# A change to a kernel

A Trainium2 kernel in raw Bass. Each change is traced through the code before it is run; then its result is given, and at the end why.

## The inputs

From the reference program:

~~~python
kernel_name = 'mk_conv_seq_d2_conv_nchw256_r4_4a30dc'
~~~

The reference program's inputs, by name, type and shape:

~~~text
x: float32 [8, 64, 32, 32]
L0_conv_ln1_scale: float32 [64]
L0_conv_ln1_bias: float32 [64]
L0_conv_w_qkv: float32 [64, 192]
L0_conv_b_qkv: float32 [192]
L0_conv_w_proj: float32 [64, 64]
L0_conv_b_proj: float32 [64]
L0_conv_rel_bias_table: float32 [225, 8]
L0_conv_ln2_scale: float32 [64]
L0_conv_ln2_bias: float32 [64]
L0_conv_w_mlp1: float32 [64, 256]
L0_conv_b_mlp1: float32 [256]
L0_conv_w_mlp2: float32 [256, 64]
L0_conv_b_mlp2: float32 [64]
L1_conv_pw1_w: float32 [64, 64]
L1_conv_pw1_b: float32 [64]
L1_conv_fc1_w: float32 [128, 64]
L1_conv_fc1_b: float32 [128]
L1_conv_fc2_w: float32 [64, 128]
L1_conv_fc2_b: float32 [64]
L1_conv_off_w: float32 [6, 64]
L1_conv_off_b: float32 [6]
L1_conv_dw3: float32 [64, 1, 3, 3]
L1_conv_dw5: float32 [64, 1, 5, 5]
L1_conv_dw7: float32 [64, 1, 7, 7]
L1_conv_pw_w: float32 [64, 192]
L1_conv_pw_b: float32 [64]
~~~

## The kernel

This version passes the check below. Parts that the changes do not touch are left out, as marked.

~~~python
import numpy as np
import concourse.bass as bass
from concourse import mybir
from contextlib import ExitStack
B, C, H, W = 8, 64, 32, 32
WS, NH, HD = 8, 8, 8
NB4 = B // 2
PIX = H * W
COLS = NB4 * PIX
G = 512
NG = COLS // G
NW = G // (WS * WS)
T = WS * WS
HIDDEN = 4 * C
KS = C // 2
KERNELS = (3, 5, 7)
# ... lines 17 to 28 stand in the diff
_p = np.arange(128)
_bh, _c = _p // C, _p % C
# ... lines 31 to 33 left out
    return r
def _valid():
# ... lines 36 to 46 stand in the diff
    "average": np.where(_bh[:, None] == _bh, 1.0 / C, 0),
    "sum_columns": (np.arange(32) >= 16)[None] & (_bh[:, None] == np.arange(32) % 16 // HD),
# ... lines 49 to 51 left out
    "earlier": np.arange(C) < (_p % KS)[:, None],
# ... lines 53 to 66 left out
    for name, size in sizes.items():
# ... lines 68 to 75 left out
def conv_seq_kernel(nc, d, out):
# ... lines 77 to 79 left out
    with ctx:
        attention_memory = ExitStack()
        def sb(name, shape, dt=F32, stack=ctx):
            return stack.enter_context(nc.sbuf_tensor(name, shape, dt))
        def sem(name):
            return ctx.enter_context(nc.semaphore(name))
# ... lines 86 to 96 left out
        vec = weight("vec")
        proj_w = weight("proj_w")
        mlp2_w = weight("mlp2_w").rearrange("p (f c) -> p f c", f=2)
        pw1_w, fc1_w, fc2_w, off_w = (weight(n) for n in ("pw1_w", "fc1_w", "fc2_w", "off_w"))
# ... lines 101 to 114 left out
        relu_out = square_logvar
# ... lines 116 to 137 left out
        rel_flipped, rel_high, rel_low = (normed2[:, 0, i * NH * T:(i + 1) * NH * T] for i in range(3))
        scratch = probs[:].rearrange("p w n -> p (w n)")
        raw = scratch[:, 0:NRAW]
        rel_raw = scratch[:, NRAW:NRAW + 2 * NH * PATCH].rearrange("p (n f h) -> p n f h", n=2, h=NH)
        rel_base, rel_whole = (scratch[:, NRAW + 2 * NH * PATCH + i * NH * T:NRAW + 2 * NH * PATCH + (i + 1) * NH * T] for i in range(2))
# ... lines 143 to 164 stand in the diff
                                ("score_rep", (SHIFTS, KS)), ("live", (3, n, NTAP)), ("score_row", (C,)), ("score_tanh", (C,)), ("below", (C,)), ("offset", (n, 6)),
                                ("gain", (n, 6)), ("shift", (n, 6)), ("pooled", (2, nb)), ("fc1_out", (n,)), ("score_col", (n,)), ("rank", (n,))):
                size = int(np.prod(shape))
                dims = " ".join("abc"[:len(shape)])
                out[name] = space[:, a0:a0 + size].rearrange(f"p ({dims}) -> p {dims}", **dict(zip("abc", shape)))
# ... lines 170 to 172 left out
        psum = ctx.enter_context(nc.psum_tensor("psum", [128, 8, 512], F32))
        NORM, MISC0, MISC1, MAX0, PROB0, PV = 0, 1, 2, 3, 5, 7
        VAR2_LAST = 2
        S = {n: sem(n) for n in (
            "zeroed", "k_blocks_zeroed", "k_blocks_set", "q_blocks_set", "k_heads_set", "q_heads_set0", "q_heads_set1", "v_set", "eps_set", "center_in", "consts_in", "x_first", "x_in0", "x_in1", "x_in2", "x_in3", "qkv_in", "raw_in", "weights_in", "rel_in0", "rel_in1",
            "pe_qkv_bias", "dv_qkv_bias", "qkv_ready", "pe_biases", "weights_ready", "dv_rel_flipped", "dv_rel_high", "dv_rel_low", "dv_center", "dv_scaled", "dv_high",
            "x_high", "ac_x1", "gauge_in0", "gauge_in1", "dv_gauge", "dv_rel_whole", "key_rows_set", "x_low", "square_low", "x1_low", "square2_low", "dv_whole2", "dv_high2",
            "pe_xc", "pe_var", "pe_q", "pe_k", "pe_v", "pe_max", "pe_maxt", "pe_scores", "pe_pv", "pe_proj", "pe_xc2", "pe_var2",
# ... lines 181 to 215 stand in the diff
            return psum[0:32, MAX0, 0:128] if s else psum[0:32, PV, 256:384]
        def max_bank(w):
            return psum[:, MAX_BANKS[w % len(MAX_BANKS)], :]
        def low_part(engine, whole, high, low):
            return engine.tensor_tensor(low, whole, high.bitcast(F32), ALU.subtract)
# ... lines 221 to 224 left out
        def low_of_x1(engine, c):
            engine.wait_ge(S["ac_x1"], c + 1)
            low_part(engine, x1[:, bass.ds(c * G, G)], parts[:, 0, :], parts[:, 1, :]).then_inc(S["x1_low"], 1)
        def low_of_square2(engine, c):
            engine.wait_ge(S["ac_sq2"], c + 1)
            low_part(engine, square2, parts[:, 0, :], parts[:, 1, :]).then_inc(S["square2_low"], 1)
        def low_of_square(engine):
            low_part(engine, square, parts[:, 0, :], parts[:, 1, :]).then_inc(S["square_low"], 1)
        def by_window(t):
            return t.rearrange("p (w t) -> p w t", t=T)
        def heads_of(half):
# ... lines 236 to 242 stand in the diff
            return t[:, half * (NH // 2):(half + 1) * (NH // 2), :]
        def not_in_half(half):
# ... lines 245 to 249 left out
        def send_gauge(engine, n, s):
# ... lines 251 to 253 left out
            else:
                engine.wait_ge(S["pe_scores"], NW * (n - 1) + (s + 1) * NW // 2)
# ... lines 256 to 266 left out
        block = ctx.enter_context(nc.Block())
        @block.sync
        def _(sp):
            def load_x(b4, columns, done):
                for bh in range(2):
                    sp.dma_start(x[bh * C:(bh + 1) * C, b4 * PIX + columns.start:b4 * PIX + columns.stop],
                                 d["x"][bh * NB4 + b4, :, columns]).then_inc(done, 16)
            load_x(0, slice(0, G), S["x_first"])
            sp.dma_start(consts[:, NFIRST:], d["consts"][:, NFIRST:]).then_inc(S["consts_in"], 16)
            side = 2 * WS - 1
            run = ((WS - 1) * side + WS) * NH
            def load_bias(n, name):
                src = bass.AP(d[name].tensor, d[name].offset, [[side * NH, WS], [NH, WS], [1, run]])
                for half in range(2):
                    rows = rel_raw[half * T:(half + 1) * T, n, :, :]
# ... lines 282 to 288 left out
            sp.dma_start(raw[:, nqkv:], d["raw"][:, nqkv:]).then_inc(S["raw_in"], 16)
            load_x(1, slice(0, PIX), S["x_in1"])
            def of_head(t, h):
                first = h // (NH // 2) * 64 + h % (NH // 2)
                return t[first:first + 64 - NH // 2 + 1:NH // 2]
            def spread_keys(n):
                sp.wait_ge(S["ac_k_high"], n + 1)
                if n == 0:
                    sp.wait_ge(S["k_heads_set"], 1)
                else:
                    sp.wait_ge(S["pe_max"], NW * n)
# ... lines 300 to 302 left out
            def spread_queries(n, half):
                if n == 0:
                    sp.wait_ge(S[f"q_heads_set{half}"], 1 + half)
                else:
                    sp.wait_ge(S["pe_scores"], NW * (n - 1) + (half + 1) * NW // 2)
                sp.wait_ge(S["dv_q_low"], n + 1)
# ... lines 309 to 316 left out
            for b4 in range(2, NB4):
                load_x(b4, slice(0, PIX), S[f"x_in{b4}"])
            for g in range(NG - 1):
                spread_queries(g + 1, 0)
                spread_queries(g + 1, 1)
                if g + 2 < NG:
# ... lines 323 to 342 stand in the diff
        @block.gpsimd
        def _(pool):
# ... lines 345 to 366 left out
            def key_blocks(n, par, s):
                pool.wait_ge(S["pe_scores"], NW * (n - 1) + (s + 1) * NW // 2)
# ... lines 369 to 372 left out
            def query_blocks(n, par):
                pool.wait_ge(S["ac_q_high"], n + 1)
                pool.wait_ge(S["pe_max"], NW * n)
# ... lines 376 to 378 left out
            def step(g, nxt, far, after, prev, par):
# ... lines 380 to 401 left out
            with pool.Fori(1, NG // 2 - 2) as i:
                step(2 * i, 2 * i + 1, 2 * i + 2, 2 * i + 3, 2 * i - 1, 0)
                step(2 * i + 1, 2 * i + 2, 2 * i + 3, 2 * i + 4, 2 * i, 1)
            step(NG - 4, NG - 3, NG - 2, NG - 1, NG - 5, 0)
            step(NG - 3, NG - 2, NG - 1, None, NG - 4, 1)
# ... lines 407 to 432 stand in the diff
            act.dma_start(vec, d["weights"][:, 0:_WAT["vec"][1]]).then_inc(S["qkv_in"], 16)
# ... lines 434 to 441 left out
            act.activation(v_blocks[:].rearrange("p a (b c) -> p (a b) c", c=32),
                           const("sum_columns").unsqueeze(1).to_broadcast([128, 2 * NW * NH, 32]), ACT.Copy).then_inc(S["v_set"], 1)
# ... lines 444 to 451 left out
            def inverse_deviation(n):
                act.wait_ge(S["pe_var"], n + 1)
                act.activation(logvar, psum[:, MISC0, :], ACT.Ln, bias=eps[:, 0:1]).then_inc(S["ac_log"], 1)
                act.wait_ge(S["ac_log"], n + 1)
                act.activation(rstd[:], logvar, ACT.Exp, scale=-0.5).then_inc(S["ac_rstd"], 1)
            def evacuate_k(n, par):
                act.wait_ge(S["pe_k"], n + 1)
                if not (isinstance(n, int) and n < 2):
                    act.wait_ge(S["k_heads_in"], 16 * NH * (n - 1))
# ... lines 461 to 463 left out
                act.activation(k_parts[:, par, :, 0, :], halves(psum[:, MISC1, :]), ACT.Identity, bias=qkv_bias[:, 1:2]).then_inc(S["ac_k_high"], 1)
# ... lines 465 to 506 left out
            def step(g, nxt, far, after, prev, par):
# ... lines 508 to 582 left out
            def gelu(n, par, blocks=range(4)):
                for m in blocks:
                    act.wait_ge(S["pe_mlp1"], 4 * n + m + 1)
                    act.activation(hidden[:, par, m, :], psum[:, HIDDEN0 + m, :], ACT.Gelu,
                                   bias=mlp1_bias[:, m % 2:m % 2 + 1]).then_inc(S["ac_gelu"], 1)
# ... lines 588 to 597 stand in the diff
                act.activation(mem["score_tanh"][0:n], mem["score_row"][0:n], ACT.Tanh, scale=0.5).then_inc(S["gate_act"], 1)
                act.wait_ge(S["gate_dve"], k * GATE_STEPS + 6)
                act.activation(mem["offset"], mem["offset"], ACT.Tanh).then_inc(S["gate_act"], 1)
                act.wait_ge(S["gate_act"], k * GATE_ACT + 2)
                act.activation(mem["gain"], mem["offset"], ACT.Tanh, scale=0.5).then_inc(S["gate_act"], 1)
                act.activation(mem["shift"], mem["offset"], ACT.Tanh).then_inc(S["gate_act"], 1)
            def even_high(u, bh):
# ... lines 605 to 617 stand in the diff
            evacuate_projection(NG - 1)
# ... lines 619 to 633 left out
            relu(3, 1, 1)
# ... lines 635 to 657 stand in the diff
                for part in range(2):
                    ins = pe.matmul(psum[:, bank, :], center_average[:, which, :], parts[:, part, :], start=part == 0, stop=part == 1)
# ... lines 660 to 672 left out
            def keys(n):
                pe.wait_ge(S["dv_normed"], n + 1)
                if not (isinstance(n, int) and n == 0):
                    pe.wait_ge(S["dv_max"], NW * (n - 1) + 6)
# ... lines 677 to 710 left out
            def scores(g, w):
# ... lines 712 to 722 left out
                bank = psum[:, PROB0 + w % 2, :]
# ... lines 724 to 729 left out
            def weighted_values(g, quad, par, nxt=None):
# ... lines 731 to 736 left out
                for p in range(4):
                    for hh in range(2):
                        for j in range(4):
                            w, head = 4 * quad + p, 4 * hh + j
                            at = (w * NH + head) * 32
                            column = (hh * 4 + p) * T
# ... lines 743 to 756 left out
            def variance2(c):
                pe.wait_ge(S["square2_low"], c + 1)
                bank = MISC0
                if isinstance(c, int) and c == NG - 1:
                    pe.wait_ge(S["ac_proj"], NG)
                    bank = VAR2_LAST
# ... lines 763 to 768 left out
            def step(g, nxt, far, prev, par):
# ... lines 770 to 843 left out
            def mlp1(n, blocks=range(4)):
                pe.wait_ge(S["dv_normed2"], 2 * n + 2)
                for m in blocks:
                    bh, f = m // 2, m % 2
                    if n > 0:
                        pe.wait_ge(S["ac_gelu"], 4 * n + m - 3)
# ... lines 850 to 852 left out
                    ins.then_inc(S["pe_mlp1"], 1)
            def mlp2(n, par):
                pe.wait_ge(S["ac_log2"], NG - 1)
                if n > 0:
                    pe.wait_ge(S["dv_x2"], n)
                for f in range(2):
                    for bh in range(2):
                        if f == 0:
                            pe.wait_ge(S["ac_gelu"], 4 * n + 2 * bh + 2)
# ... lines 862 to 864 left out
            def pointwise1(n, half):
                pe.wait_ge(S["dv_x2"], n + 1)
                if n == 1:
                    pe.wait_ge(S["ac_log2"], NG)
# ... lines 869 to 875 stand in the diff
                pe.matmul(psum[:, GATE, 8:8 + 6 * n], ones, mem["off_products"].rearrange("p b t -> p (b t)"), start=True, stop=True)
                pe.matmul(psum[:, GATE, 0:n], fc1_w, gaps[:, 0, 2 * GATES[k][0]:2 * GATES[k][0] + n], start=True,
                          stop=True).then_inc(S["gate_pe"], 1)
            def gate_scores(k):
                mem, n = gates[k], 2 * GATES[k][1]
                pe.wait_ge(S["gate_dve"], k * GATE_STEPS + 4)
                pe.matmul(psum[0:n, GATE, 64:64 + C], mem["fc1_out"], fc2_w, start=True, stop=True).then_inc(S["gate_pe"], 1)
            def gate_spread(k):
# ... lines 884 to 887 left out
                pe.matmul(psum[:, GATE, 0:n], mem["score_rep"][0:n], consts[0:n, a:a + n], start=True, stop=True).then_inc(S["gate_pe"], 1)
# ... lines 889 to 917 left out
            mlp2(6, 0)
# ... lines 919 to 955 stand in the diff
            gate_spread(2)
            low_passes(1, 0)
            high_passes(1, 1)
            low_passes(1, 1)
            with pe.Fori(2, NB4) as b4:
# ... lines 961 to 964 left out
        def _(dve):
# ... lines 966 to 980 left out
            dve.tensor_tensor(qkv_bias[:], psum[:, PV, 0:3], vec[:, 4:7], ALU.add).then_inc(S["dv_qkv_bias"], 1)
            dve.wait_ge(S["dv_qkv_bias"], 1)
            dve.tensor_scalar(q_bias[:], qkv_bias[:, 0:1], SCALE, None, ALU.mult).then_inc(S["qkv_ready"], 1)
            def other_weights():
                dve.wait_ge(S["raw_in"], 16)
                dve.wait_ge(S["pe_biases"], 1)
                dve.tensor_scalar(mlp1_raw, mlp1_raw, vec[:, 2:3], None, ALU.mult).then_inc(S["dv_scaled"], 1)
# ... lines 988 to 1011 left out
            def keys_bias():
                dve.wait_ge(S["rel_in0"], 32)
                rows = patches(0)
# ... lines 1015 to 1051 left out
            def divide_by_sums(g, quad):
# ... lines 1053 to 1057 left out
                for hh in range(2):
                    mine = slice(hh * blocks, (hh + 1) * blocks)
# ... lines 1060 to 1073 left out
            def add_mlp(n):
                dve.wait_ge(S["pe_mlp2"], n + 1)
                mine = x2[:, bass.ds(n * G, G)]
                dve.scalar_tensor_tensor(mine, psum[:, MLP, :], vec[:, 8:9], mine, ALU.add, ALU.add).then_inc(S["dv_x2"], 1)
# ... lines 1078 to 1088 left out
            def step(g, nxt, far, prev, older, par):
# ... lines 1090 to 1146 left out
                low_of_normed2(NG - 2, bh)
            add_mlp(1)
# ... lines 1149 to 1154 stand in the diff
                mem, (b0, nb) = gates[k], GATES[k]
                dve.wait_ge(S["zeroed"], NZERO)
                dve.wait_ge(S["dv_hsum"], 2 * (b0 + nb))
                dve.wait_ge(S["ac_relu"], 2 * (b0 + nb))
                for i, sums in enumerate((h_sum, r_sum)):
# ... lines 1160 to 1171 left out
                dve.tensor_tensor(mem["off_products"], gaps[:, 1, 2 * b0:2 * (b0 + nb)].unsqueeze(2).to_broadcast(full),
                                  off_w.unsqueeze(1).to_broadcast(full), ALU.mult).then_inc(S["gate_dve"], 1)
            def gate_hidden(k):
                mem, n = gates[k], 2 * GATES[k][1]
                dve.wait_ge(S["gate_pe"], k * GATE_PE + 1)
                dve.tensor_scalar(mem["fc1_out"], psum[:, GATE, 0:n], vec[:, 13:14], 0.0, ALU.add, ALU.max).then_inc(S["gate_dve"], 1)
            def gate_scores(k):
# ... lines 1179 to 1181 left out
                dve.tensor_tensor(row, psum[0:n, GATE, 64:64 + C], fc2_bias[0:n], ALU.add).then_inc(S["gate_dve"], 1)
                dve.tensor_tensor(mem["offset"], psum[:, GATE, 8:8 + 6 * n].rearrange("p (b t) -> p b t", t=6),
                                  off_bias.unsqueeze(1).to_broadcast([128, n, 6]), ALU.add).then_inc(S["gate_dve"], 1)
# ... lines 1185 to 1198 left out
            def gate_mask(k):
# ... lines 1200 to 1205 left out
                every = psum[:, GATE, 128:128 + n * C].rearrange("p (b c) -> p b c", c=C)
                dve.tensor_tensor(equal, every, col, ALU.is_equal).then_inc(S["gate_dve"], 1)
                dve.tensor_tensor(greater, every, col, ALU.is_gt)
                step_done(k, 13)
                dve.tensor_tensor(equal, equal, const("earlier").unsqueeze(1).to_broadcast([128, n, C]), ALU.mult).then_inc(S["gate_dve"], 1)
                step_done(k, 14)
                dve.tensor_tensor(greater, greater, equal, ALU.add).then_inc(S["gate_dve"], 1)
                step_done(k, 15)
                dve.tensor_reduce(mem["rank"], greater, AX.X, ALU.add).then_inc(S["gate_dve"], 1)
                step_done(k, 16)
                dve.tensor_scalar(mem["rank"], mem["rank"], float(KS), None, ALU.is_lt).then_inc(S["gate_dve"], 1)
            def gate_taps(k):
                mem, n = gates[k], 2 * GATES[k][1]
                mine = tap_w[:, :, 2 * GATES[k][0]:2 * GATES[k][0] + n, :]
                dve.wait_ge(S["gate_act"], k * GATE_ACT + 4)
                dve.tensor_scalar(mem["gain"], mem["gain"], 0.5, 1.5, ALU.mult, ALU.add).then_inc(S["gate_dve"], 1)
# ... lines 1222 to 1226 left out
                dve.tensor_tensor(mem["live"], const("valid").rearrange("p (m t) -> p m t", t=NTAP).unsqueeze(2).to_broadcast(full),
                                  mem["rank"].unsqueeze(1).unsqueeze(3).to_broadcast(full), ALU.mult).then_inc(S["gate_dve"], 1)
                step_done(k, 19)
                dve.tensor_tensor(mine, mine, by_kernel(mem["shift"], 1), ALU.add).then_inc(S["gate_dve"], 1)
                step_done(k, 21)
                dve.tensor_tensor(mine, mine, mem["live"], ALU.mult).then_inc(S["gate_dve"], 1)
                step_done(k, 22)
            def products(b4, bh):
                dve.tensor_tensor(taps_window(whole_w[:, bh], 2), *factors(b4, bh, 2), ALU.mult)
                dve.tensor_tensor(product5[:], *factors(b4, bh, 1), ALU.mult)
# ... lines 1237 to 1268 stand in the diff
            high_of_normed2(NG - 1)
            for bh in range(2):
# ... lines 1271 to 1286 left out
            pool_image(4, 2, 0)
            gate_means(1)
# ... lines 1289 to 1301 stand in the diff
            gate_taps(1)
            pool_image(7, 3, 1)
            gate_means(2)
            whole_weights(1, 0)
            gate_hidden(2)
            result(0, 0)
            low_weights(1, 0)
            whole_weights(1, 1)
            gate_scores(2)
            gate_spread(2)
            result(0, 1)
            low_weights(1, 1)
            gate_mask(2)
            gate_taps(2)
            for b4 in range(2, NB4):
                for bh in range(2):
                    whole_weights(b4, bh)
                    result(b4 - 1, bh)
                    low_weights(b4, bh)
            result(NB4 - 1, 0)
            result(NB4 - 1, 1)
def _pack(sizes, parts):
    at, n = _columns(sizes)
    packed = np.zeros((128, n), np.float32)
    for name, blocks in parts.items():
        for row, column, v in blocks:
            v = v.reshape(len(v), -1)
            packed[row:row + v.shape[0], at[name][0] + column:at[name][0] + column + v.shape[1]] = v
    return packed
def _layout(inputs):
    a = {k: np.asarray(v) for k, v in inputs.items()}
    L0, L1 = "L0_conv_", "L1_conv_"
    kernels = []
# ... lines 1335 to 1341 stand in the diff
    halves = (0, C)
    proj_rows = [(j * 32 + hh * 16 + bh * HD, bh * C, w_proj[(4 * hh + j) * HD:(4 * hh + j + 1) * HD])
# ... lines 1344 to 1349 left out
    vec = [(r, 0, by_channel) for r in halves] + [(hh * 64 + bh * 32, 4, qk_bias[hh]) for hh in range(2) for bh in range(2)] + [(0, 11, a[L0 + "b_mlp1"].reshape(2, 128).T), (0, 13, a[L1 + "fc1_b"].reshape(128, 1))]
# ... lines 1351 to 1388 left out
~~~

## The check

Each version is built for the chip and then run in the instruction-level simulator with its race detector on. The run must end, and the outputs must be finite and agree with the reference within bounds. A version can fail by a data race, a semaphore race, a deadlock, NaN or inf, wrong values, a read of memory that it has not written, or a refusal by the build. The simulator fills memory that was never written with NaN and refuses most reads of bytes that still belong to an earlier tile.

## Change 1, to the kernel above

~~~diff
--- before.py
+++ after.py
@@ -17,12 +17,24 @@
 TAP = 7
 PAD = TAP // 2
 PATCH = WS * (2 * WS - 1)
-PW = W + 2 * PAD
-PIMG = PW * (H + 2 * PAD)
+PITCH = W // 2 + 2
+PLANE = PITCH * (H + 2 * PAD) // 2 + 1
+STREAM = 2 * (PLANE + PITCH) - 1
+IMAGE = 3 * STREAM
+NIMAGE = 3
 SHIFTS = 128 // KS
 NKT = (TAP + 1) // SHIFTS * TAP
-SIMG = PW * (PIMG // PW - (SHIFTS - 1))
 NTAP = NKT
+SHIFT_OF = (0, 2, 1, 3)
+COLUMN_OF = (0, 6, 1, 5, 3, 2, 4)
+NSLOT = 11
+NTILE = NKT // TAP * NSLOT
+ODD, EVEN, PAIRS = range(3)
+SUBFILTERS = ((PAIRS, ((2, 0), (4, 1), (3, 2))),
+              (EVEN, ((0, 0), (9, 1), (6, 2), (8, 3))),
+              (ODD, ((7, 0), (5, 1), (10, 2), (1, 3))))
+SPAN = (H // 2 - 1) * PITCH + W // 2
+SHIFTED = 2 * PITCH + 3 + SPAN
 GATES = ((0, 1), (1, 1), (2, NB4 - 2))
 EPS1 = 1e-5
 SCALE = float(HD) ** -0.5
@@ -36,11 +48,11 @@
     v = np.zeros((128, len(KERNELS), NKT), np.float32)
     for i, k in enumerate(KERNELS):
         o = (TAP - k) // 2
-        for shift in range(SHIFTS):
+        for block, shift in enumerate(SHIFT_OF):
             for t in range(NKT):
-                dy, dx = SHIFTS * (t // TAP) + shift, t % TAP
+                dy, dx = SHIFTS * (t // TAP) + shift, COLUMN_OF[t % TAP]
                 if o <= dy < TAP - o and o <= dx < TAP - o:
-                    v[shift * KS:(shift + 1) * KS, i, t] = 1
+                    v[block * KS:(block + 1) * KS, i, t] = 1
     return v.reshape(128, -1)
 _CONST = {
     "center": np.where(_bh[:, None] == _bh, (_p[:, None] == _p) - 1.0 / C, 0),
@@ -143,22 +155,25 @@
         qkv_raw, proj_raw, mlp1_raw = (raw[:, a:b] for a, b in _RAT.values())
         qkv_raw = qkv_raw.rearrange("p (i o) -> p i o", i=3)
         attention_memory.close()
-        images = sb("images", [128, 2, NB4, PIMG], F32R)
-        shifted = sb("shifted", [128, 2, 2, SIMG], F32R)
-        conv_w0 = sb("conv_w0", [128, 2, NKT, 128], F32R)
-        before_v = 2 * NH * G + 8 * G + NH * G + 4 * G + NW * NH * T
-        small = sb("small", [128, before_v - 2 * NB4 * PIMG - 4 * SIMG - 2 * NKT * 128])
+        images = sb("images", [128, NIMAGE, 2, IMAGE], F32R)
+        shifted = sb("shifted", [128, 2, 2, 3, SHIFTED], F32R)
+        conv_w0 = sb("conv_w0", [128, 2, NTILE, 2 * C], F32R)
+        small = sb("small", [128, 2 * NH * G + 8 * G + NH * G + 4 * G + NW * NH * T - 2 * NIMAGE * IMAGE - 12 * SHIFTED - 4 * NTILE * C])
         hidden = sb("hidden", [128, 2, 4, G])
         gate0_memory = sb("gate0_memory", [128, 896])
         product5 = sb("product5", [128, 2, 5, C])
         product3 = sb("product3", [128, 2, 3, C])
         gate1_memory = sb("gate1_memory", [128, 896])
+        tap_memory = sb("tap_memory", [128, 3 * B * NTAP + 128])
+        pair_sums = sb("pair_sums", [128, 2, G // 2])
+        whole_w = sb("whole_w", [128, 2, NKT // TAP, NSLOT, C])
+        shared = sb("shared", [128, 2, H // 2 * PITCH])
+        added = sb("added", [128, G])
+        conv_w1 = sb("conv_w1", [128, 2, NTILE, 2 * C], F32R)
         gate2_memory = sb("gate2_memory", [128, 1408])
-        whole_w = sb("whole_w", [128, 2, NKT, C])
-        conv_w1 = sb("conv_w1", [128, 2, NKT, 128], F32R)
         conv_w = (conv_w0, conv_w1)
-        tap_w = small[:, 0:3 * B * NTAP].rearrange("p (m b t) -> p m b t", m=3, b=B)
-        ones = small[:, 3 * B * NTAP:3 * B * NTAP + 128]
+        tap_w = tap_memory[:, 0:3 * B * NTAP].rearrange("p (m b t) -> p m b t", m=3, b=B)
+        ones = tap_memory[:, 3 * B * NTAP:]
         def gate_memory(space, nb):
             n, a0, out = 2 * nb, 0, {}
             for name, shape in (("off_products", (n, 6)), ("greater", (n, C)), ("equal", (n, C)), ("diag", (n, C)),
@@ -181,35 +196,38 @@
             "ac_sq", "ac_log", "ac_rstd", "ac_q_high", "ac_k_high", "ac_v", "ac_probs", "ac_proj", "ac_sq2", "ac_log2", "ac_rstd2",
             "dv_normed", "dv_k_low", "dv_q_low", "k_heads_in", "q_blocked", "q_blocks_in", "k_blocks_in0", "k_blocks_in1", "q_heads_in0", "q_heads_in1", "dv_max", "dv_turned", "dv_inv", "dv_ratios", "dv_att", "dv_x1", "dv_normed2",
             "pe_mlp1", "pe_mlp2", "pe_pw1", "ac_gelu", "ac_relu", "dv_x2", "dv_hsum",
-            "po_images",
+            "po_images", "dv_pairs", "pe_shared", "dv_added", "ac_shared", "hi_in0", "hi_in1", "lo_in0", "lo_in1",
             "gate_dve", "gate_pe", "gate_act", "dv_product", "dv_whole", "po_no_row", "ac_high", "ac_odd", "ac_odd_high", "low_weights", "dv_odd",
             "shift_in0", "shift_in1", "pe_conv", "dv_result", "out_done")}
-        HIDDEN0, MLP, PW1, GATE, CONV0 = 3, 1, (7, 2), 0, 3
+        HIDDEN0, MLP, PW1, GATE = 3, 1, (7, 2), 0
+        CONV = ((3, 4, 5), (1, 6, 7))
         def x_view(g, s):
             base = g * G + s * (G // 2)
             return x[:, bass.ds(base, G // 2)].rearrange("p (a w b) -> p w a b", a=WS, b=WS)
         def stripe(t, s):
             return t[:, s * (G // 2):(s + 1) * (G // 2)].rearrange("p (w a b) -> p w a b", a=WS, b=WS)
-        def image_rows(part, n, b4, half):
-            img = images[:, part, bass.ds(b4, 1), :].rearrange("p b (y x) -> p (b y) x", x=PW)
-            return img[:, PAD + half * 16:PAD + half * 16 + 16, PAD:PAD + W]
+        def image_rows(part, b4, half, stream, planes):
+            first = stream * STREAM + (half * 8 + 1) * PITCH + 1
+            step = PLANE + PITCH
+            rows = images[:, b4 % NIMAGE, part, first:first + (planes - 1) * step + 8 * PITCH - 2]
+            return bass.AP(rows.tensor, rows.offset, [list(rows.ap[0]), [step, planes], [PITCH, 8], [1, W // 2]])
+        def columns(part, b4, half):
+            return image_rows(part, b4, half, ODD, 4)
+        def pair_columns(part, b4, half):
+            return image_rows(part, b4, half, PAIRS, 2)
+        def by_rows(t):
+            return t.rearrange("p (v y k) -> p v y k", y=8, k=W // 2)
         def taps_window(w, m):
-            o = (TAP - KERNELS[m]) // 2
-            return w.rearrange("p (h x) o -> p h x o", x=TAP)[:, :, o:TAP - o, :]
+            return w[:, :, TAP - KERNELS[m]:TAP, :]
         def factors(b4, bh, m):
-            o = (TAP - KERNELS[m]) // 2
             shape = [128, NKT // TAP, KERNELS[m], C]
             tap = tap_w[:, m, bass.ds(2 * b4 + bh, 1), :]
-            tap = tap.rearrange("p b (h x) -> p (b h) x", x=TAP)[:, :, o:TAP - o]
+            tap = tap.rearrange("p b (h x) -> p (b h) x", x=TAP)[:, :, TAP - KERNELS[m]:]
             return tap.unsqueeze(3).to_broadcast(shape), fuse_w[:, m, :].unsqueeze(1).unsqueeze(1).to_broadcast(shape)
-        def odd_row_weights(copy, bh, part, shifts):
-            w = conv_w[bh][:, part].bitcast(F32)
-            for shift in shifts:
-                if shift > 0:
-                    ins = copy(conv_w[bh][shift * KS:(shift + 1) * KS, part, :, C:], w[(shift - 1) * KS:shift * KS, :, 0:C])
-                else:
-                    ins = copy(conv_w[bh][0:KS, part, TAP:, C:], w[128 - KS:, 0:TAP, 0:C])
-            return ins
+        ODD_ROWS = ((64, 0, 64, 0, 0, NTILE), (32, 64, 32, 0, 0, NTILE), (0, 96, 32, NSLOT, 0, NSLOT))
+        def odd_rows(bh, part, move):
+            to, of, n, t0, f0, size = ODD_ROWS[move]
+            return (conv_w[bh][to:to + n, part, t0:t0 + size, C:], conv_w[bh][of:of + n, part, f0:f0 + size, 0:C])
         GATE_STEPS, GATE_PE, GATE_ACT = 22, 3, 4
         MAX_BANKS = (MAX0, MAX0 + 1, MISC1)
         def maxima_bank(s):
@@ -236,7 +254,7 @@
             return slice(half * (NH // 2), (half + 1) * (NH // 2))
         def halves(t):
             return t.rearrange("p (s c) -> p s c", s=2)
-        NZERO, NBORDER = 2, 3
+        NZERO, NBORDER = 2, 6
         def patches(n):
             return rel_raw[:, n, :, :].rearrange("p (a b) h -> p h a b", a=WS)[:, :, :, 0:WS]
         def of_half(t, half):
@@ -323,20 +341,37 @@
                     spread_keys(g + 2)
             def copy_images(b4, bh):
                 sp.wait_ge(S["po_images"], NBORDER + 2 * b4 + 2)
-                for r in range(SHIFTS):
-                    src = images[bh * C:bh * C + KS, :, bass.ds(b4, 1), r * PW:r * PW + SIMG].rearrange("p l b f -> p (l b) f")
-                    sp.dma_start(shifted[r * KS:(r + 1) * KS, bh, :, :].bitcast(F32), src.bitcast(F32)).then_inc(S[f"shift_in{bh}"], 16)
+                for block, shift in enumerate(SHIFT_OF):
+                    first = (1 - shift % 2) * PLANE + shift // 2 * PITCH
+                    planes = images[bh * C:bh * C + KS, b4 % NIMAGE].rearrange("p l (i f) -> p (l i) f", f=STREAM)[:, :, first:first + SHIFTED]
+                    sp.dma_start(shifted[block * KS:(block + 1) * KS, bh].rearrange("p l i f -> p (l i) f").bitcast(F32),
+                                 planes.bitcast(F32)).then_inc(S[f"shift_in{bh}"], 16)
+            def move(bh, part, moves, done):
+                for m in moves:
+                    to, of = odd_rows(bh, part, m)
+                    sp.dma_start(to.bitcast(F32), of.bitcast(F32)).then_inc(S[f"{done}{bh}"], 16)
+            def move_high(u, bh):
+                sp.wait_ge(S["ac_high"], u + 1)
+                move(bh, 0, (1, 2), "hi_in")
+            def move_low(u, bh, moves):
+                sp.wait_ge(S["low_weights"], u + 1)
+                move(bh, 1, moves, "lo_in")
             def store(b4, bh):
                 sp.wait_ge(S["dv_result"], 2 * b4 + bh + 1)
                 sp.dma_start(out[bass.ds(bh * NB4 + b4, 1), :, :].rearrange("b c f -> (b c) f"),
                              x2[bh * C:(bh + 1) * C, bass.ds(b4 * PIX, PIX)]).then_inc(S["out_done"], 16)
             copy_images(0, 0)
             copy_images(0, 1)
-            with sp.Fori(0, NB4 - 1) as i:
+            move_high(0, 0)
+            move_low(0, 0, range(3))
+            move_high(1, 1)
+            move_low(1, 1, range(3))
+            for i in range(NB4 - 1):
                 for bh in range(2):
                     sp.wait_ge(S["pe_conv"], 2 * i + bh + 1)
                     copy_images(i + 1, bh)
                     store(i, bh)
+                    move_low(2 * i + bh + 2, bh, (1, 2))
             for bh in range(2):
                 store(NB4 - 1, bh)
             sp.wait_ge(S["out_done"], 16 * B)
@@ -407,26 +442,30 @@
             step(NG - 2, NG - 1, None, None, NG - 3, 0)
             step(NG - 1, None, None, None, NG - 2, 1)
             pool.wait_ge(S["pe_scores"], NW * NG)
-            every = images[:].rearrange("p l b f -> p (l b) f").bitcast(F32)
-            edge = PAD * PW + PAD
-            pool.memset(every[:, :, 0:edge], 0.0).then_inc(S["po_images"], 1)
-            pool.memset(every[:, :, edge + W:edge + W + (H - 1) * PW].rearrange("p i (y x) -> p i y x", x=PW)[:, :, :, 0:2 * PAD], 0.0
-                        ).then_inc(S["po_images"], 1)
-            pool.memset(every[:, :, PIMG - edge:], 0.0).then_inc(S["po_images"], 1)
+            every = images[:].rearrange("p n l (i f) -> p (n l i) f", f=STREAM).bitcast(F32)
+            for plane in range(2):
+                zeros = every[:, :, plane * PLANE:(plane + 1) * PLANE]
+                pool.memset(zeros[:, :, 0:2 * PITCH + 2], 0.0).then_inc(S["po_images"], 1)
+                pool.memset(zeros[:, :, 3 * PITCH - 1:17 * PITCH - 1].rearrange("p i (y k) -> p i y k", k=PITCH)[:, :, :, 0:3], 0.0
+                            ).then_inc(S["po_images"], 1)
+                pool.memset(zeros[:, :, 17 * PITCH - 1:], 0.0).then_inc(S["po_images"], 1)
             pool.wait_ge(S["pe_pv"], 2 * NG)
             pool.memset(ones, 1.0).then_inc(S["zeroed"], 1)
             def low_image(n, b4, half):
                 pool.wait_ge(S["ac_relu"], n + 1)
-                pool.tensor_tensor(image_rows(1, n, b4, half), relu_out[:, half, :].rearrange("p (y x) -> p y x", x=W),
-                                   image_rows(0, n, b4, half).bitcast(F32), ALU.subtract).then_inc(S["po_images"], 1)
+                pool.tensor_tensor(columns(1, b4, half), by_rows(relu_out[:, half, :]), columns(0, b4, half).bitcast(F32), ALU.subtract)
+                pool.wait_ge(S["dv_pairs"], n + 1)
+                pool.tensor_tensor(pair_columns(1, b4, half), by_rows(pair_sums[:, half, :]),
+                                   pair_columns(0, b4, half).bitcast(F32), ALU.subtract).then_inc(S["po_images"], 1)
             def no_row(bh):
-                pool.memset(conv_w[bh][0:KS, :, 0:TAP, C:].bitcast(F32), 0.0).then_inc(S["po_no_row"], 1)
+                pool.memset(conv_w[bh][0:KS, :, 0:NSLOT, C:].bitcast(F32), 0.0).then_inc(S["po_no_row"], 1)
             no_row(0)
-            for n in range(NG):
+            for n in range(5):
                 low_image(n, n // 2, n % 2)
-                if n == 2:
-                    pool.wait_ge(S["pe_mlp1"], 4 * (NG // 2))
-                    no_row(1)
+            pool.wait_ge(S["pe_mlp1"], 4 * NG)
+            no_row(1)
+            for n in range(5, NG):
+                low_image(n, n // 2, n % 2)
         @block.scalar
         def _(act):
             act.dma_start(consts[:, 0:NFIRST], d["consts"][:, 0:NFIRST]).then_inc(S["center_in"], 16)
@@ -588,10 +627,12 @@
             def relu(n, b4, half):
                 act.wait_ge(S["pe_pw1"], n + 1)
                 act.wait_ge(S["po_images"], n + NBORDER - 1)
+                if n == 2 * NIMAGE:
+                    act.wait_ge(S["shift_in0"], 16 * SHIFTS)
+                    act.wait_ge(S["shift_in1"], 16 * SHIFTS)
                 bank = psum[:, PW1[half], :]
                 act.activation(relu_out[:, half, :], bank, ACT.Relu, bias=vec[:, 9:10], accum_out=r_sum[:, n:n + 1])
-                act.activation(image_rows(0, n, b4, half), bank.rearrange("p (y x) -> p y x", x=W), ACT.Relu,
-                               bias=vec[:, 9:10]).then_inc(S["ac_relu"], 1)
+                act.activation(columns(0, b4, half), by_rows(bank), ACT.Relu, bias=vec[:, 9:10]).then_inc(S["ac_relu"], 1)
             def gate(k):
                 mem, n = gates[k], 2 * GATES[k][1]
                 act.wait_ge(S["gate_dve"], k * GATE_STEPS + 5)
@@ -605,13 +646,25 @@
                 act.wait_ge(S["dv_whole"], u + 1)
                 if not (isinstance(u, int) and u < 2):
                     act.wait_ge(S["pe_conv"], u - 1)
-                act.copy(conv_w[bh][:, 0, :, 0:C], whole_w[:, bh]).then_inc(S["ac_high"], 1)
+                act.copy(conv_w[bh][:, 0, :, 0:C], whole_w[:, bh].rearrange("p h t c -> p (h t) c")).then_inc(S["ac_high"], 1)
+            def odd_high(u, bh, moves=range(3)):
                 act.wait_ge(S["ac_high"], u + 1)
+                for m in moves:
+                    to, of = odd_rows(bh, 0, m)
+                    ins = act.copy(to, of.bitcast(F32))
+                ins.then_inc(S["ac_odd_high"], 1)
+            def odd_low(u, bh):
+                act.wait_ge(S["low_weights"], u + 1)
+                to, of = odd_rows(bh, 1, 0)
+                act.copy(to, of.bitcast(F32)).then_inc(S["ac_odd"], 1)
             def high_weights(u, bh):
                 even_high(u, bh)
-                odd_row_weights(act.copy, bh, 0, range(SHIFTS)).then_inc(S["ac_odd_high"], 1)
-                act.wait_ge(S["low_weights"], u + 1)
-                odd_row_weights(act.copy, bh, 1, range(2)).then_inc(S["ac_odd"], 1)
+                odd_high(u, bh)
+                odd_low(u, bh)
+            def keep_shared(u, bh):
+                act.wait_ge(S["pe_shared"], u + 1)
+                act.activation(shared[:, bh, 0:SPAN], psum[:, CONV[bh][0], 0:SPAN], ACT.Identity, bias=vec[:, 10:11]
+                               ).then_inc(S["ac_shared"], 1)
             gelu(0, 0)
             act.wait_ge(S["pe_pv"], 2 * NG)
             gelu(1, 1, range(0, 2))
@@ -635,23 +688,25 @@
             gelu(6, 0)
             relu(4, 2, 0)
             even_high(0, 0)
-            odd_row_weights(act.copy, 0, 0, range(1, 2))
             gelu(7, 1)
+            odd_high(0, 0, range(1))
             relu(5, 2, 1)
-            odd_row_weights(act.copy, 0, 0, (0, 2, 3)).then_inc(S["ac_odd_high"], 1)
             relu(6, 3, 0)
             gate(1)
             even_high(1, 1)
-            odd_row_weights(act.copy, 1, 0, range(SHIFTS)).then_inc(S["ac_odd_high"], 1)
+            odd_high(1, 1, range(1))
             relu(7, 3, 1)
-            act.wait_ge(S["low_weights"], 2)
-            odd_row_weights(act.copy, 1, 1, range(2)).then_inc(S["ac_odd"], 1)
+            keep_shared(0, 0)
             high_weights(2, 0)
             gate(2)
+            keep_shared(1, 1)
             high_weights(3, 1)
             with act.Fori(2, NB4) as b4:
                 for bh in range(2):
+                    keep_shared(2 * b4 + bh - 2, bh)
                     high_weights(2 * b4 + bh, bh)
+            keep_shared(2 * NB4 - 2, 0)
+            keep_shared(2 * NB4 - 1, 1)
         @block.tensor
         def _(pe):
             def over_channels(bank, which):
@@ -869,7 +924,10 @@
                 if n > 1:
                     pe.wait_ge(S["ac_relu"], n - 1)
                     pe.wait_ge(S["dv_hsum"], n - 1)
-                pe.matmul(psum[:, PW1[half], :], pw1_w, x2[:, bass.ds(n * G, G)], start=True, stop=True).then_inc(S["pe_pw1"], 1)
+                pixels = x2[:, bass.ds(n * G, G)].rearrange("p (y v k q) -> p q v y k", v=2, q=2, k=W // 2)
+                for q in range(2):
+                    ins = pe.matmul(psum[:, PW1[half], q * G // 2:(q + 1) * G // 2], pw1_w, pixels[:, q], start=True, stop=True)
+                ins.then_inc(S["pe_pw1"], 1)
             def gate_means(k):
                 mem, n = gates[k], 2 * GATES[k][1]
                 pe.wait_ge(S["gate_dve"], k * GATE_STEPS + 3)
@@ -919,37 +977,55 @@
             pointwise1(6, 0)
             gate_scores(1)
             mlp2(7, 1)
-            def passes(bh, w_part, tiles):
-                for t in tiles:
-                    y, x0 = t // TAP * SHIFTS, t % TAP
+            def passes(bh, w_part, g):
+                stream, tiles = SUBFILTERS[g]
+                last = NKT // TAP * len(tiles) - 1
+                for i, (h, (slot, column)) in enumerate((h, tile) for h in range(NKT // TAP) for tile in tiles):
+                    first = h * (SHIFTS // 2) * PITCH + column
                     for part in range(2 - w_part):
-                        img = shifted[:, bh, part, :].rearrange("p (y x) -> p y x", x=PW)
-                        ins = pe.matmul(psum[:, CONV0 + bh, :], conv_w[bh][:, w_part, t, :], img[:, y:y + H - 1:2, x0:x0 + W],
-                                        start=t == 0 and w_part + part == 0, stop=t == NKT - 1 and w_part == 1)
+                        ins = pe.matmul(psum[:, CONV[bh][g], 0:SPAN], conv_w[bh][:, w_part, h * NSLOT + slot, :], shifted[:, bh, part, stream, first:first + SPAN],
+                                        start=i == 0 and w_part + part == 0, stop=i == last and w_part == 1)
                 return ins
-            def high_passes(b4, bh, tiles=range(NKT)):
+            def high_weights_in(b4, bh):
                 u = 2 * b4 + bh
-                if tiles[0] == 0:
+                if isinstance(b4, int) and b4 == 0:
                     pe.wait_ge(S["po_no_row"], bh + 1)
+                    pe.wait_ge(S[f"hi_in{bh}"], 32)
+                    pe.wait_ge(S["ac_odd_high"], bh + 1)
+                    if bh == 0:
+                        pe.wait_ge(S["ac_gelu"], 4 * NG)
+                    else:
+                        pe.wait_ge(S["dv_x2"], NG)
+                        pe.wait_ge(S["ac_relu"], NG - 1)
+                        pe.wait_ge(S["dv_hsum"], NG - 1)
+                else:
                     pe.wait_ge(S["ac_odd_high"], u + 1)
-                    pe.wait_ge(S[f"shift_in{bh}"], 16 * SHIFTS * (b4 + 1))
-                    if not (isinstance(b4, int) and b4 == 0):
-                        pe.wait_ge(S["dv_result"], u - 1)
-                passes(bh, 0, tiles)
+                    pe.wait_ge(S["dv_result"], u - 1)
+                pe.wait_ge(S[f"shift_in{bh}"], 16 * SHIFTS * (b4 + 1))
             def low_passes(b4, bh):
                 u = 2 * b4 + bh
-                if not (isinstance(b4, int) and u == 0):
-                    pe.wait_ge(S["ac_odd"], u)
-                pe.wait_ge(S["dv_odd"], u + 1)
-                passes(bh, 1, range(NKT)).then_inc(S["pe_conv"], 1)
-            high_passes(0, 0, range(0, TAP))
+                if not (isinstance(b4, int) and b4 == 0):
+                    pe.wait_ge(S["ac_odd"], u - 1)
+                pe.wait_ge(S[f"lo_in{bh}"], 32 * b4 + 48)
+                passes(bh, 1, 0).then_inc(S["pe_shared"], 1)
+                passes(bh, 1, 1)
+                passes(bh, 1, 2).then_inc(S["pe_conv"], 1)
+            def high_passes(b4, bh):
+                high_weights_in(b4, bh)
+                for g in range(3):
+                    passes(bh, 0, g)
+            high_weights_in(0, 0)
+            passes(0, 0, 0)
+            passes(0, 0, 1)
             gate_spread(1)
             pointwise1(7, 1)
-            high_passes(0, 0, range(TAP, NKT))
+            passes(0, 0, 2)
             low_passes(0, 0)
-            high_passes(0, 1, range(0, TAP))
+            high_weights_in(0, 1)
+            passes(1, 0, 0)
+            passes(1, 0, 1)
             gate_means(2)
-            high_passes(0, 1, range(TAP, NKT))
+            passes(1, 0, 2)
             gate_scores(2)
             low_passes(0, 1)
             high_passes(1, 0)
@@ -1149,6 +1225,9 @@
             def pool_image(n, b4, half):
                 dve.wait_ge(S["ac_relu"], n + 1)
                 dve.tensor_reduce(h_sum[:, bass.ds(n, 1)], psum[:, PW1[half], :], AX.X, ALU.add).then_inc(S["dv_hsum"], 1)
+                odd, even = (relu_out[:, half, q * G // 2:(q + 1) * G // 2] for q in range(2))
+                dve.tensor_tensor(pair_sums[:, half, :], odd, even, ALU.add)
+                dve.tensor_tensor(pair_columns(0, b4, half), by_rows(odd), by_rows(even), ALU.add).then_inc(S["dv_pairs"], 1)
             def step_done(k, n):
                 dve.wait_ge(S["gate_dve"], k * GATE_STEPS + n)
             def gate_means(k):
@@ -1237,32 +1316,42 @@
                 dve.tensor_tensor(product3[:], *factors(b4, bh, 0), ALU.mult).then_inc(S["dv_product"], 1)
             def add_products(b4, bh):
                 u = 2 * b4 + bh
-                dve.wait_ge(S["dv_product"], 2 * u + 1)
-                window = taps_window(whole_w[:, bh], 1)
+                w = whole_w[:, bh]
+                dve.wait_ge(S["dv_product"], 4 * u + 1)
+                window = taps_window(w, 1)
                 dve.tensor_tensor(window, window, product5[:], ALU.add).then_inc(S["dv_product"], 1)
-                dve.wait_ge(S["dv_product"], 2 * u + 2)
-                window = taps_window(whole_w[:, bh], 0)
-                dve.tensor_tensor(window, window, product3[:], ALU.add).then_inc(S["dv_whole"], 1)
+                dve.wait_ge(S["dv_product"], 4 * u + 2)
+                window = taps_window(w, 0)
+                dve.tensor_tensor(window, window, product3[:], ALU.add).then_inc(S["dv_product"], 1)
+                dve.wait_ge(S["dv_product"], 4 * u + 3)
+                even = w[:, :, 0:10, :].rearrange("p h (i j) c -> p h i (j c)", j=5)[:, :, :, 0:2 * C]
+                odd = w[:, :, 2:4, :].rearrange("p h j c -> p h (j c)").unsqueeze(2).to_broadcast([128, 2, 2, 2 * C])
+                dve.tensor_tensor(w[:, :, 7:11, :].rearrange("p h (i j) c -> p h i (j c)", j=2), even, odd, ALU.subtract
+                                  ).then_inc(S["dv_product"], 1)
+                dve.wait_ge(S["dv_product"], 4 * u + 4)
+                dve.tensor_tensor(w[:, :, 5:7, :], w[:, :, 5:7, :], w[:, :, 4:5, :].to_broadcast([128, 2, 2, C]), ALU.subtract
+                                  ).then_inc(S["dv_whole"], 1)
             def whole_weights(b4, bh):
                 products(b4, bh)
                 add_products(b4, bh)
-            def low_even(b4, bh):
+            def low_weights(b4, bh):
                 dve.wait_ge(S["ac_high"], 2 * b4 + bh + 1)
-                low_part(dve, whole_w[:, bh], conv_w[bh][:, 0, :, 0:C], conv_w[bh][:, 1, :, 0:C]).then_inc(S["low_weights"], 1)
-            def low_odd(b4, bh, shifts=range(2, SHIFTS)):
-                dve.wait_ge(S["low_weights"], 2 * b4 + bh + 1)
-                odd_row_weights(dve.tensor_copy, bh, 1, shifts).then_inc(S["dv_odd"], 1)
-            def low_weights(b4, bh):
-                low_even(b4, bh)
-                low_odd(b4, bh)
+                low_part(dve, whole_w[:, bh].rearrange("p h t c -> p (h t) c"), conv_w[bh][:, 0, :, 0:C], conv_w[bh][:, 1, :, 0:C]).then_inc(S["low_weights"], 1)
             def result(b4, bh):
-                dve.wait_ge(S["pe_conv"], 2 * b4 + bh + 1)
+                u = 2 * b4 + bh
+                dve.wait_ge(S["pe_conv"], u + 1)
+                dve.wait_ge(S["ac_shared"], u + 1)
+                b = CONV[bh][1]
+                rows = lambda t: t.rearrange("p q (y k) -> p q y k", k=PITCH)[:, :, :, 0:W // 2]
+                made = rows(psum[:, b:b + 2, 0:H // 2 * PITCH])
+                both = rows(shared[:, bh:bh + 1, :]).to_broadcast([128, 2, H // 2, W // 2])
+                dve.tensor_tensor(added[:].rearrange("p (y k q) -> p q y k", q=2, k=W // 2), made, both, ALU.add).then_inc(S["dv_added"], 1)
+                dve.wait_ge(S["dv_added"], u + 1)
                 r = slice(bh * C, (bh + 1) * C)
                 image = x2[r, bass.ds(b4 * PIX, PIX)].rearrange("p (y two x) -> p y two x", two=2, x=W)
                 for parity in range(2):
-                    rows = image[:, :, parity, :]
-                    made = psum[parity * C:(parity + 1) * C, CONV0 + bh, :].rearrange("p (y x) -> p y x", x=W)
-                    ins = dve.scalar_tensor_tensor(rows, made, vec[parity * C:(parity + 1) * C, 10:11], rows, ALU.add, ALU.add)
+                    line = image[:, :, parity, :]
+                    ins = dve.tensor_tensor(line, line, added[parity * C:(parity + 1) * C, :].rearrange("p (y x) -> p y x", x=W), ALU.add)
                 ins.then_inc(S["dv_result"], 1)
             pool_image(0, 0, 0)
             normalise2(NG - 1)
@@ -1289,13 +1378,12 @@
             products(0, 1)
             add_mlp(6)
             gate_hidden(1)
-            low_even(0, 0)
+            low_weights(0, 0)
             add_products(0, 1)
             pool_image(5, 2, 1)
             gate_scores(1)
             gate_spread(1)
             add_mlp(7)
-            low_odd(0, 0, range(SHIFTS))
             pool_image(6, 3, 0)
             low_weights(0, 1)
             gate_mask(1)
@@ -1335,7 +1423,7 @@
     for k in KERNELS:
         o = (TAP - k) // 2
         w = np.pad(a[f"{L1}dw{k}"][:KS, 0], ((0, 0), (o, o + 1), (o, o)))
-        kernels.append(w.reshape(KS, NKT // TAP, SHIFTS, TAP).transpose(2, 0, 1, 3).reshape(128, NTAP))
+        kernels.append(w.reshape(KS, NKT // TAP, SHIFTS, TAP).transpose(2, 0, 1, 3)[list(SHIFT_OF)][..., list(COLUMN_OF)].reshape(128, NTAP))
     by_depth = np.arange(C).reshape(2, NH // 2, HD).transpose(0, 2, 1).reshape(-1)
     order = np.stack([by_depth, by_depth, np.arange(C)])
     w_qkv, w_proj, w_mlp1 = np.stack([a[L0 + "w_qkv"][:, i * C + order[i]] for i in range(3)], axis=1), a[L0 + "w_proj"], a[L0 + "w_mlp1"]
~~~

### Trace

1. Hunks in order.
- Constants: images become three parity streams (ODD, EVEN, PAIRS), with 11 weight slots per tap-row group.
- `_valid`: block and column order follow `SHIFT_OF` and `COLUMN_OF`.
- Memory: `images`, `shifted`, `conv_w0/1`, `whole_w` are resized; `tap_memory`, `pair_sums`, `shared`, `added` are new.
- Semaphores and banks: `dv_pairs`, `pe_shared`, `dv_added`, `ac_shared`, `hi_in*`, `lo_in*`; `CONV = ((3, 4, 5), (1, 6, 7))`.
- NBORDER becomes 6.
- SP: plane copies, weight moves by DMA, a Python loop.
- Pool: six border memsets, pair low parts, `no_row(1)` moved.
- ACT: relu into four planes, `odd_high`, `odd_low`, `keep_shared`.
- PE: pointwise1 in two halves, three subfilters.
- DVE: pair sums, slot differences, new `result`.
- Layout: tap order.

2. Sizes. PITCH = 18, PLANE = 18*38//2+1 = 343, STREAM = 721, IMAGE = 2163, SPAN = 286, SHIFTED = 325, NTILE = 22. `small` is 22528 - 12978 - 3900 - 5632 = 18 floats, positive. The later buffers grow by about 20 KB per partition; the total cannot be formed because the other allocations are left out.

3. Do all image bytes get written? Per plane the memsets cover 0..37, then three columns at 53, 71, ... 287, then 305..342. What remains is columns 2..16 of rows 2..16. ODD and PAIRS data fill columns 1..16 and EVEN fills 2..17, so all remaining bytes are data. The 361-element plane step gives offsets 19, 380, 741, 1102, which are ODD row 1 column 1, ODD row 2 column 1 of the second plane, EVEN column 2, and likewise. The largest copy ends at 343+18+325 = 686, and a pass ends at 39+286 = 325. Bounds hold.

4. Can relu(0) race with the sixth memset? It waits for `n + NBORDER - 1` = 5. The sixth writes plane-1 offsets 305 and up; half 0 ends near 179. relu(1) waits for 6. For n = 2 the value 7 includes low_image(0), which itself waited on `dv_pairs`, so reuse of `relu_out` and `pair_sums` is covered.

5. Image slot reuse: relu(6) writes slot 0 again. `if n == 2 * NIMAGE:` waits for 64 on both `shift_in` semaphores, the whole of copies (0,0) and (0,1). Copies for image 1 start only after `pe_conv`, so their increments cannot satisfy it falsely. Closed.

6. Arithmetic. Slots 0..6 hold w0,w6,w1,w5,w3,w2,w4; windows `7-K:7` are right for K = 3, 5, 7. Slots 7..10 become w0-w1, w6-w5, w2-w1, w4-w5, and slots 5,6 become w2-w3, w4-w3. P[j] = O[j]+E[j+1], so PAIRS gives w1,w3,w5 times P. Adding EVEN yields w0E+w2E+w4E+w6E plus the odd terms for even x; adding ODD yields the odd-x output. The block order with moves 64<-0, 32<-64 and 0<-96 at the next row group equals a one-row shift, and `no_row` zeroes the missing group. Values agree.

7. Counts. `dv_product` rises four times per unit, matching `4 * u + 1..4`. `ac_odd` starts at unit 2, matching `u - 1`. `lo_in` is 48, 80, 112, 144, matching `32 * b4 + 48`. `hi_in` is 32 once, and ACT does move 0. All agree.

8. Cycle through the first trips? ACT reaches relu(6) once low_image(4) and the copies finish; gate(1) follows DVE `gate_scores(1)`; PE `gate_spread(1)` sits behind two groups whose inputs exist. Later, `result(0, 0)` needs `keep_shared(0, 0)`, which stands before `high_weights(2, 0)`; `low_weights(1, 0)` follows that result and feeds `odd_low`. In the middle, unit 4 needs `pe_conv` 3 and `low_weights` 5, both reachable; the last two `keep_shared` calls follow the loop. No cycle appears in the printed lines.

9. PSUM banks. Unit 0 waits for all gelu before banks 3, 4, 5. Unit 1 waits `dv_x2` 8, `ac_relu` 7 and `dv_hsum` 7 before banks 1, 6, 7. Reuse is gated by `dv_result >= u - 1`, and that result waited for `ac_shared`. `made` reads at most 15*18+15 = 285, inside the 286 written. No conflict.

10. Are the operands of the new `result` legal? The first add takes PSUM and SBUF, both from partition 0. The second is `dve.tensor_tensor(line, line, added[parity * C:(parity + 1) * C, :]...)`, with `line` starting at `bh * C`. Before, `made` was in PSUM; now both inputs are in SBUF. For bh=0: parity 0 starts at 0 and 0; parity 1 starts at 0 and 64. For bh=1: parity 0 starts at 64 and 0. Half of the instructions therefore have SBUF inputs in different quadrants.

11. Does a line close that? The Trainium skill on VectorE says the compiler back end compares the start partitions of a `tensor_tensor`'s SBUF inputs and refuses it with NCC_IBIR297 when they differ. It also says such an instruction can hang together with a later one: after `result(0, 0)` comes `low_weights(1, 0)`, whose wait is on `ac_high`, not on the add, and whose second SBUF input shares quadrants 2 and 3 with `added[64:128]`. No wait on `dv_result` stands between them on that engine. This does not close.

12. Remaining: `odd_rows` copies have one input each, so differing input and output partitions raise no such conflict. `no_row(1)` after `pe_mlp1` 32 is reached, since mlp1(7) waits on ACT only for gelu(6), which stands before relu(7), the first relu that needs a low image from behind this wait. The two pointwise matmuls write disjoint columns and accumulate nothing.

13. Semaphores, values and coverage hold in the printed lines. The one fault is the final add with SBUF inputs at partitions 0 and 64, certain in form and met at build. If the build did not apply that check, the simulator might accept it, which is the main doubt. The forecast is a refusal by the build.

Verdict before the run: the build refuses it (chance of passing: 36 in 100).

### Result

The version failed with a data race.

~~~text
RaceCondition: Serialization hazard (Vector (DVE) instruction with SBUF inputs in different quadrants then Vector (DVE) read through the second SBUF read interface): the earlier instruction is DVE instruction #390 and engine DVE is only synchronized with DVE instructions through #388 when the current instruction issues; the earlier instruction's two SBUF tensor inputs start in different quadrants (groups of 32 partitions), the current one has two SBUF tensor inputs or may run in a two-port perf mode (trn2: and reads a quadrant of the earlier one's second input), and the engine does not wait until it is empty before any instruction after the earlier one, the current one included: it can hang.
Earlier instruction:
I-4332 : DVE TensorTensor out=[dt.float32@x_set+32:[[4096, 64], [64, 16], [1, 32]]] in=[dt.float32@x_set+32:[[4096, 64], [64, 16], [1, 32]], dt.float32@added_set+32768:[[512, 64], [1, 512]]] op=AluOpType.add  update:S[dv_result]++1
Current instruction:
I-4334 : DVE TensorTensor wait:S[ac_high]>=3 out=[dt.float32r@conv_w0_set+2816:[[5632, 128], [128, 22], [1, 64]]] in=[dt.float32@whole_w_set:[[2816, 128], [1, 1408]], dt.float32@conv_w0_set:[[5632, 128], [128, 22], [1, 64]]] op=AluOpType.subtract  update:S[low_weights]++1
~~~

## Trying a fix

Steps 10 and 11 found this fault. `I-4332` is the parity-1 add of `result(0, 0)`, with inputs at `x_set` partition 0 and `added_set` partition 64; `I-4334` is `low_weights(1, 0)`, which waits only for `ac_high` 3. The repair keeps the sum in PSUM, leaving one SBUF input.

~~~diff
--- before.py
+++ after.py
@@ -1346,11 +1346,11 @@
                 made = rows(psum[:, b:b + 2, 0:H // 2 * PITCH])
                 both = rows(shared[:, bh:bh + 1, :]).to_broadcast([128, 2, H // 2, W // 2])
-                dve.tensor_tensor(added[:].rearrange("p (y k q) -> p q y k", q=2, k=W // 2), made, both, ALU.add).then_inc(S["dv_added"], 1)
+                dve.tensor_tensor(made, made, both, ALU.add).then_inc(S["dv_added"], 1)
                 dve.wait_ge(S["dv_added"], u + 1)
                 r = slice(bh * C, (bh + 1) * C)
                 image = x2[r, bass.ds(b4 * PIX, PIX)].rearrange("p (y two x) -> p y two x", two=2, x=W)
                 for parity in range(2):
-                    line = image[:, :, parity, :]
-                    ins = dve.tensor_tensor(line, line, added[parity * C:(parity + 1) * C, :].rearrange("p (y x) -> p y x", x=W), ALU.add)
+                    line = image[:, :, parity, :].rearrange("p y (k q) -> p q y k", q=2)
+                    ins = dve.tensor_tensor(line, line, made[parity * C:(parity + 1) * C], ALU.add)
                 ins.then_inc(S["dv_result"], 1)
             pool_image(0, 0, 0)
~~~

Each add in `result` now has one PSUM and one SBUF input, so neither can be the earlier half of the hazard. The sum overwrites `made` element for element; `dv_added` orders its readers and `dv_result` still holds back the next passes on those banks. Counts and sizes stay, and `added` keeps its space so that later buffers do not move. The risks are the rearranged view of `line` and a second fault that the first one hid. Chance of passing: 80 in 100.

The patched version passed the check.

The run confirms that the check passes with the sum kept in PSUM; the patched version was not run on a chip. The patch cures the fault: neither final add has a second SBUF input, and no wait was added. It gives up the use of `added`, whose 512 floats per partition stay allocated and idle.

## Why change 1 failed

The rule is the VectorE page's trn2 model, which the message states too: after an instruction with two SBUF tensor inputs that start in different quadrants, a later one that reads a quadrant of its second input through the second SBUF read interface needs a wait on the earlier one, an explicit DRAIN or a held instruction after the earlier one; the later one may itself be the held one. Before the change `made` lay in PSUM, so each add had one SBUF tensor input. The model says that such a pair can hang a chip; the page's NCC_IBIR297 refusal did not appear here.

The trace in hindsight. Step 11 found the right pair. Step 13 went wrong: it ranked a build refusal first, "certain in form and met at build", and added that otherwise "the simulator might accept it", against step 11's own finding.

Its forecast rested on this check's build applying NCC_IBIR297, a doubt that it named but did not weigh against the hazard. The page gives that test to the compiler back end; the check builds each version for the chip and then runs it in an instruction-level simulator with its race detector on. The version got through to the detector.

Step 11 also left out the test for a held instruction. By the page's `held()`, `low_weights(1, 0)` is not held: its inputs and output start in quadrant 0, as the first input and the output of the add do. The bh = 1 instance is closed: the two parity adds read `added[0:64]` and `added[64:128]` as second inputs, which share no quadrant, and `low_weights(1, 1)` then starts in quadrant 0 after quadrant 2 and is held. Only the bh = 0 calls followed by `low_weights` expose the hazard. The patched version takes the operand from PSUM again, so none of them does.

To carry over. When a DVE operand moves from PSUM to SBUF, compare the start quadrants of both SBUF inputs, then, if they differ, follow the next DVE instructions for one that reads a quadrant of that second input through the second read interface, as its own second SBUF tensor input or as its first input in a two-port mode. The pair is exposed if there is no wait on the earlier instruction, no DRAIN and no held instruction after it, up to and including the later one. Where the printed lines show such a pair, forecast the detector's hazard and not only the compiler's refusal.
